# A change to a kernel

A Trainium2 kernel in raw Bass. Each change is traced through the code before it is run; then its result is given, and at the end why.

## The inputs

From the reference program:

~~~python
kernel_name = 'mk_decoder_preln_d2_seqx_r8_595d64'
~~~

The reference program's inputs, by name, type and shape:

~~~text
x: float32 [8, 128, 256]
ctx_2048: float32 [8, 128, 256]
L0_attn_w_f: float32 [256, 256]
L0_attn_w_i: float32 [256, 256]
L0_attn_w_v: float32 [256, 256]
L0_attn_w_q: float32 [256, 256]
L0_attn_w_ro: float32 [256, 256]
L0_attn_w_aux: float32 [256, 256]
L0_attn_w_up: float32 [256, 256]
L0_attn_w_gate: float32 [256, 256]
L0_attn_w_down: float32 [256, 256]
L0_attn_init_state: float32 [256]
L0_xattn_wq: float32 [256, 256]
L0_xattn_bq: float32 [256]
L0_xattn_wkv: float32 [512, 256]
L0_xattn_bkv: float32 [512]
L0_xattn_wp: float32 [256, 256]
L0_xattn_bp: float32 [256]
L0_ffn_gate_w: float32 [32, 256]
L0_ffn_bias_corr: float32 [32]
L0_ffn_up_w: float32 [32, 128, 256]
L0_ffn_down_w: float32 [32, 256, 128]
L0_ffn_shared_up_w: float32 [512, 256]
L0_ffn_shared_down_w: float32 [256, 512]
L1_attn_wq: float32 [256, 256]
L1_attn_wk: float32 [128, 256]
L1_attn_wv: float32 [128, 256]
L1_attn_wo: float32 [256, 256]
L1_xattn_w: float32 [256]
L1_xattn_u: float32 [256]
L1_ffn_weight: int8 [256, 256]
L1_ffn_w_scale: float32 [256, 1]
L1_ffn_bias: float32 [256]
~~~

## The kernel

This version passes the check below. Parts that the changes do not touch are left out, as marked.

~~~python
from contextlib import ExitStack
import numpy as np
import concourse.bass as bass
from concourse import mybir
F32 = mybir.dt.float32
F32R = mybir.dt.float32r
BF16 = mybir.dt.bfloat16
F16 = mybir.dt.float16
U32 = mybir.dt.uint32
I8 = mybir.dt.int8
I32 = mybir.dt.int32
ALU = mybir.AluOpType
ACT = mybir.ActivationFunctionType
AX = mybir.AxisListType
P = 128
BATCH, SEQ, D = 8, 128, 256
KC = D // P
TOK = BATCH * SEQ
PAIRS = BATCH // 2
HEADS, HD = 16, 16
GROUPS = 4
CH = HEADS // GROUPS
VC = HD + 1
EXPERTS, TOPK, CAP, HID = 32, 4, 128, 128
EGROUPS, KEPT_GROUPS = 8, 4
# ... lines 26 to 33 left out
ATT_SCALE = HD ** -0.5
# ... lines 35 to 37 left out
def build(nc, t):
    ctx = ExitStack()
    with ctx:
        def sb(name, shape, dt=F32):
            return ctx.enter_context(nc.sbuf_tensor(name, shape, dt))
# ... lines 43 to 45 left out
        def views(buffer):
            at = 0
            def take(shape):
                nonlocal at
                size = int(np.prod(shape[1:]))
                part = buffer[:, at:at + size]
                at += size
                names = "abcd"[:len(shape) - 1]
                if len(names) == 1:
                    return part
                return part.rearrange(f"p ({' '.join(names)}) -> p {' '.join(names)}",
                                      **{n: int(k) for n, k in zip(names, shape[1:])})
            return take
        ident = sb("ident", [P, P])
        identb = sb("identb", [P, P], BF16)
# ... lines 61 to 67 stand in the diff
        lower_g = sb("lower_g", [P, EGROUPS, EGROUPS])
        scratch = sb("scratch", [P, 36 * 256])
# ... lines 70 to 83 stand in the diff
        sup = sb("sup", [P, KC, SHARED])
        sdown = sb("sdown", [P, SC, D])
        decay = sb("decay", [P, KC])
        bonus = sb("bonus", [P, KC])
# ... lines 88 to 94 left out
        pickf, beforef = take([P, CH, P]), take([P, P])
# ... lines 96 to 103 left out
        bank = [ctx.enter_context(nc.psum_tensor(f"bank{i}", [P, 512], F32)) for i in range(8)]
        ld = sems("ld", "x const w0 kv0 rows qw l1 moe")
        cst = sems("cst", "ident pick small vones wfb")
        qs = sems("qw", "scale i b T row diag evacT evacrow")
# ... lines 108 to 122 left out
        def dve_norm(v, n, b, out):
            i = n * BATCH + b
            v.wait_ge(LN.rstd, i + 1)
            v.tensor_scalar(out, x_sb[:, b, :], ln_mv[:, i, 0:1], ln_rstd[:, i:i + 1],
                            ALU.subtract, ALU.mult).then_inc(LN.h, 1)
# ... lines 128 to 132 left out
        def dve_quant(v, z, b, src, least, free_q):
            v.tensor_reduce(z.am[:, b:b + 1], src, AX.X, ALU.max, apply_absolute_value=True).then_inc(z.sem.step, 1)
            v.wait_ge(z.sem.step, 4 * b + 1)
            v.tensor_scalar(z.s[:, b:b + 1], z.am[:, b:b + 1], 1.0 / 127.0, least,
                            ALU.mult, ALU.max).then_inc(z.sem.step, 1)
# ... lines 138 to 212 left out
        def dve_a_norm(v, p):
            for i in range(2):
                b = 2 * p + i
                if p >= 2:
                    v.wait_ge(A.hT, p - 1)
                dve_norm(v, 0, b, a_h[:, p % 2, i, :])
        def dve_a(v, p):
            v.wait_ge(A.tv, p + 1)
            v.scalar_tensor_tensor(out=a_av[:], in0=a_tv[:], scalar=1.0, in1=psA(3),
                                   op0=ALU.add, op1=ALU.mult).then_inc(A.av, 1)
            v.wait_ge(A.av, p + 1)
            v.wait_ge(A.ti, p + 1)
            v.scalar_tensor_tensor(out=a_b4[:], in0=a_ti[:], scalar=1.0, in1=a_av[:],
                                   op0=ALU.add, op1=ALU.mult).then_inc(A.b4, 1)
            v.wait_ge(A.b4, p + 1)
            v.wait_ge(A.tf, p + 1)
            for c in range(KC):
                v.scalar_tensor_tensor(out=a_b4[:, c, ::SEQ], in0=a_tf[:, c, ::SEQ], scalar=init4[:, c:c + 1],
                                       in1=a_b4[:, c, ::SEQ], op0=ALU.mult, op1=ALU.add).then_inc(A.fix, 1)
# ... lines 232 to 234 left out
            v.tensor_tensor_scan(a_st[:].rearrange("p c n -> p (c n)"), a_tf[:].rearrange("p c n -> p (c n)"),
                                 a_b4[:].rearrange("p c n -> p (c n)"), 0.0, ALU.mult, ALU.add).then_inc(A.st, 1)
# ... lines 237 to 240 left out
            v.scalar_tensor_tensor(out=a_z[:], in0=psA(4), scalar=0.25, in1=a_st[:],
                                   op0=ALU.mult, op1=ALU.mult).then_inc(A.z, 1)
# ... lines 243 to 245 left out
            v.scalar_tensor_tensor(out=a_r[:], in0=a_tz[:], scalar=1.0, in1=a_z[:],
                                   op0=ALU.add, op1=ALU.mult).then_inc(A.r, 1)
            v.wait_ge(A.tg, p + 1)
            v.scalar_tensor_tensor(out=a_gg[:], in0=a_tg[:], scalar=1.0, in1=psA(5),
                                   op0=ALU.add, op1=ALU.mult).then_inc(A.gg, 1)
            v.wait_ge(A.gg, p + 1)
            v.wait_ge(A.U, p + 1)
            v.tensor_tensor(a_u2[:], a_gg[:], psA(6), ALU.mult).then_inc(A.u2, 1)
        def dve_a_residual(v, p):
            v.wait_ge(A.y, p + 1)
# ... lines 256 to 271 stand in the diff
            return bank[4][:, 0:HEADS * VC].rearrange("p (h d) -> p h d", h=HEADS)
# ... lines 273 to 287 stand in the diff
            if j == 0:
                pe.wait_ge(T.ccT, b + 1)
# ... lines 290 to 300 stand in the diff
            pe.wait_ge(T.pt, n + 1)
            if j == 0:
# ... lines 303 to 317 stand in the diff
            act.wait_ge(T.E, n + 1)
            if n >= 2:
                act.wait_ge(T.O, n - 1)
            act.activation(att.pt[:, n % 2], bank4(2 + j % 2), ACT.Exp, scale=ATT_SCALE).then_inc(T.pt, 1)
        def act_max_t(act, T, b):
            act.wait_ge(T.ccp, b + 1)
# ... lines 324 to 354 stand in the diff
            v.wait_ge(T.rs, b + 1)
            free()
            v.tensor_tensor(att.o[:, b % 2].rearrange("p (h d) -> p h d", h=HEADS), o_bank()[:, :, 0:HD],
                            att.rs[:, :].unsqueeze(2).to_broadcast([P, HEADS, HD]), ALU.mult).then_inc(T.o, 1)
        T = sems("att", ATT_SEMS)
        zq = quant_buffers("zq")
        zo = quant_buffers("zo")
        def pe_b_step(pe, s):
            P_, S_, E_, O_ = (s if s < BATCH else None, s - 1 if 1 <= s <= BATCH else None,
                              s - 2 if 2 <= s < BATCH + 2 else None, s - 3 if s >= 3 else None)
            if P_ is not None:
                b = P_
                pe.wait_ge(zq.sem.q, b + 1)
                if b >= 1:
                    pe.wait_ge(T.v1, b)
# ... lines 370 to 372 left out
                mm.then_inc(T.hTp, 1)
            for j in range(GROUPS):
                if S_ is not None:
                    pe_scores(pe, T, S_, j)
                if E_ is not None:
                    pe_scores_t(pe, T, E_, j)
                    if j >= 1:
                        pe_values(pe, T, E_, j - 1)
# ... lines 381 to 390 stand in the diff
                    if b >= 2:
                        pe.wait_ge(T.ccT, b - 1)
                    for k in range(KC):
                        mm = pe.matmul(bank[7][:, 0:D], att.hTb[:, b % 2, k, :], qwT[:, 0, k, :],
                                       start=(k == 0), stop=(k == KC - 1))
                    mm.then_inc(T.Qp, 1)
                if j == 1:
                    if O_ is not None:
                        b = O_
                        pe.wait_ge(zo.sem.q, b + 1)
                        if P_ is not None:
                            pe.wait_ge(T.q1, P_ + 1)
                        else:
                            pe.wait_ge(T.ccT, min(s - 1, BATCH))
# ... lines 405 to 407 left out
                        mm.then_inc(T.oTp, 1)
                    if P_ is not None:
                        b = P_
                        pe.wait_ge(T.hT, b + 1)
                        for k in range(KC):
                            mm = pe.matmul(bank[6][:, 0:D], ctxT[:, k, b * P:(b + 1) * P], wv0[:, k, :],
                                           start=(k == 0), stop=(k == KC - 1))
                        mm.then_inc(T.Vp, 1)
                if j == 2 and O_ is not None:
                    pe.wait_ge(T.oT, O_ + 1)
                    for k in range(KC):
# ... lines 419 to 431 stand in the diff
                def free():
                    if O_ is not None:
                        pe.wait_ge(T.yt, O_ + 1)
                    elif P_ is not None:
                        pe.wait_ge(T.q1, P_ + 1)
                pe_max_t(pe, T, S_, free)
        def act_b_step(act, s):
            if s < BATCH:
                b = s
                act.wait_ge(T.hTp, b + 1)
                if b >= 2:
                    act.wait_ge(T.Qp, b - 1)
                act.copy(att.hTb[:, b % 2], bank[6][:, 0:P].bitcast(BF16).rearrange("p (k n) -> p k n", k=KC))\
                   .then_inc(T.hT, 1)
# ... lines 446 to 457 stand in the diff
                    if b >= 1:
# ... lines 459 to 466 stand in the diff
            if b % 2 == 0:
                v.wait_ge(A.res, b // 2 + 1)
            dve_stats(v, 1, b)
            dve_norm(v, 1, b, att.h[:, b % 2, :])
            v.wait_ge(LN.h, 1 * BATCH + b + 1)
            def free():
                if b >= 2:
                    v.wait_ge(T.hTp, b - 1)
            dve_quant(v, zq, b, att.h[:, b % 2, :], 1e-8, free)
        def dve_b_step(v, s):
            P_, S_, O_ = (s if s < BATCH else None, s - 1 if 1 <= s <= BATCH else None, s - 3 if s >= 3 else None)
            if O_ is not None:
# ... lines 479 to 481 left out
                def free():
                    if b >= 2:
                        v.wait_ge(T.oTp, b - 1)
                dve_quant(v, zo, b, att.o[:, b % 2], 1e-8, free)
            for j in range(GROUPS):
                if S_ is not None:
                    dve_rowmax(v, T, S_, j)
# ... lines 489 to 501 stand in the diff
                    b = P_
                    v.wait_ge(T.Vp, b + 1)
                    if b >= 3:
                        v.wait_ge(T.O, GROUPS * (b - 2))
                    v.tensor_tensor(att.v1[:, b % 3, :, 0:HD], bank[6][:, 0:D].rearrange("p (h d) -> p h d", h=HEADS),
                                    bv.rearrange("p (h d) -> p h d", h=HEADS), ALU.add).then_inc(T.v1, 1)
                if O_ is not None and j == 2:
                    b = O_
                    v.wait_ge(T.y, b + 1)
                    if b >= 1:
                        v.wait_ge(T.res, b)
                    v.scalar_tensor_tensor(out=att.y[:], in0=bank[7][:, 0:D], scalar=zo.s[:, b:b + 1],
                                           in1=qw_row[:, 1, :], op0=ALU.mult, op1=ALU.mult).then_inc(T.yt, 1)
# ... lines 515 to 524 stand in the diff
            if s < BATCH:
# ... lines 526 to 542 stand in the diff
                      "xT xTs up hr h2 dn ye acc "
                      "in0 in1 in2 in3 out0 out1 out2 out3 gat0 gat1")
        h3 = views(h3_flat)([P, BATCH, D])
        hT3 = views(hT3_flat)([P, KC, TOK])
# ... lines 547 to 560 left out
        c_w4, c_p4, c_ok, c_wv, c_drop, c_row = (sb(f"c_{n}", [P, BATCH, TOPK]) for n in "w4 p4 ok wv drop row".split())
# ... lines 562 to 578 left out
        def pe_c(pe):
            for b in range(BATCH):
                pe.wait_ge(LN.h, 2 * BATCH + b + 1)
                if b >= 2:
                    pe.wait_ge(C.hT, b - 1)
                else:
                    pe.wait_ge(T.nm, GROUPS * BATCH)
                for k in range(KC):
                    mm = pe.transpose(bank[b % 2][:, k * P:(k + 1) * P], h3[:, b, k * P:(k + 1) * P], ident[:, :])
                mm.then_inc(C.hTp, 1)
            for b in range(BATCH):
                pe.wait_ge(C.hT, b + 1)
                if b == 0:
                    pe.wait_ge(T.pt, GROUPS * BATCH)
# ... lines 593 to 771 left out
        def dve_c_combine(v, b):
# ... lines 773 to 775 left out
            for k in range(TOPK):
                v.scalar_tensor_tensor(out=x_sb[:, b, :], in0=g_y[:, b % 2, k, :], scalar=c_wv[:, b, k:k + 1],
                                       in1=x_sb[:, b, :], op0=ALU.mult, op1=ALU.add).then_inc(C.acc, 1)
                v.wait_ge(C.acc, TOPK * b + k + 1)
        def pool_c_scatter(g):
            g.wait_ge(C.srow, 1)
            g.wait_ge(C.zeroed, 16 * 4)
            for b in range(BATCH):
                for k in range(TOPK):
                    g.indirect_dma_start(xe_dram, bass.IndirectOffsetOnAxis(ap=c_srow[:, b, k:k + 1], axis=0),
                                         h3[:, b, :], None, bounds_check=EXPERTS * CAP - 1, oob_is_err=False)\
                     .then_inc(C.scat, 16)
        def pool_c_gather(g, b):
# ... lines 789 to 795 left out
            for k in range(TOPK):
                g.indirect_dma_start(g_y[:, b % 2, k, :], None, ye_dram,
                                     bass.IndirectOffsetOnAxis(ap=c_grow[:, b, k:k + 1], axis=0),
                                     bounds_check=EXPERTS * CAP - 1, oob_is_err=False).then_inc(gat[b % 2], 16)
        def pe_d_step(pe, s):
            P_, S_, E_, O_ = (s if s < BATCH else None, s - 1 if 1 <= s <= BATCH else None,
                              s - 2 if 2 <= s < BATCH + 2 else None, s - 3 if s >= 3 else None)
            if P_ is not None:
                b = P_ + BATCH
                pe.wait_ge(LN.h, 2 * BATCH + b + 1)
                if b >= 1:
                    pe.wait_ge(T.v1, b)
                for k in range(KC):
                    mm = pe.transpose(bank[6][:, k * P:(k + 1) * P], att.h[:, b % 2, k * P:(k + 1) * P], ident[:, :])
                mm.then_inc(T.hTp, 1)
            for j in range(GROUPS):
                if S_ is not None:
                    pe_scores(pe, T, S_ + BATCH, j)
                if E_ is not None:
                    pe_scores_t(pe, T, E_ + BATCH, j)
                    if j >= 1:
                        pe_values(pe, T, E_ + BATCH, j - 1)
                if j == 0 and P_ is not None:
# ... lines 819 to 828 stand in the diff
                    if O_ is not None:
                        b = O_ + BATCH
                        pe.wait_ge(T.o, b + 1)
                        if S_ is not None or s - 2 < BATCH:
                            pe.wait_ge(T.ccT, BATCH + min(s - 1, BATCH))
                        for k in range(KC):
                            mm = pe.transpose(bank[7][:, k * P:(k + 1) * P], att.o[:, b % 2, k * P:(k + 1) * P],
                                              ident[:, :])
                        mm.then_inc(T.oTp, 1)
                    if P_ is not None:
                        b = P_ + BATCH
                        for k in range(KC):
                            mm = pe.matmul(bank[6][:, 0:D], att.hT[:, b % 2, k, :], wv1[:, k, :],
                                           start=(k == 0), stop=(k == KC - 1))
                        mm.then_inc(T.Vp, 1)
                if j == 2 and O_ is not None:
                    pe.wait_ge(T.oT, O_ + BATCH + 1)
                    for k in range(KC):
# ... lines 847 to 860 stand in the diff
                def free():
                    if O_ is not None:
                        pe.wait_ge(T.res, O_ + BATCH + 1)
                pe_max_t(pe, T, S_ + BATCH, free)
        def act_d_step(act, s):
            if s < BATCH:
                b = s + BATCH
                act.wait_ge(T.hTp, b + 1)
                if b >= 2:
                    act.wait_ge(T.QT, b - 1)
                act.copy(att.hT[:, b % 2], bank[6][:, 0:D].rearrange("p (k n) -> p k n", k=KC)).then_inc(T.hT, 1)
            for j in range(GROUPS):
                if 2 <= s < BATCH + 2:
                    act_exp(act, T, s - 2 + BATCH, j)
                if j == 0 and s < BATCH:
                    b = s + BATCH
# ... lines 877 to 891 stand in the diff
            dve_stats(v, 3, b)
            v.wait_ge(T.hTp, BATCH + b - 1)
            dve_norm(v, 3, b, att.h[:, b % 2, :])
        def dve_d_step(v, s):
            P_, S_, O_ = (s if s < BATCH else None, s - 1 if 1 <= s <= BATCH else None, s - 3 if s >= 3 else None)
            if O_ is not None:
                b = O_ + BATCH
                def free():
                    if b >= 2:
                        v.wait_ge(T.oTp, b - 1)
                dve_attended(v, T, b, free)
# ... lines 903 to 915 stand in the diff
                    if b >= 3:
                        v.wait_ge(T.O, GROUPS * (b - 2))
                    v.tensor_copy(att.v1[:, b % 3, :, 0:HD], bank[6][:, 0:D].rearrange("p (h d) -> p h d", h=HEADS))\
                     .then_inc(T.v1, 1)
                if O_ is not None and j == 2:
# ... lines 921 to 930 stand in the diff
        E = sems("e", "hTp kT e ma mb a1 e1 a2 e2 ov kv p q x2 num den rd y yTp res zero")
        take = views(scratch)
        f_h = take([P, 2, 2, D])
# ... lines 934 to 941 left out
        def pe_e_in(pe, p):
# ... lines 943 to 947 left out
            else:
                pe.wait_ge(T.nm, 2 * GROUPS * BATCH)
            for i in range(2):
                for k in range(KC):
                    mm = pe.transpose(e_bank(0)[:, k, i, :], f_h[:, p % 2, i, k * P:(k + 1) * P], ident[:, :])
            mm.then_inc(E.hTp, 1)
        def pe_e_out(pe, p):
            pe.wait_ge(E.y, p + 1)
            if p >= 1:
                pe.wait_ge(E.res, p)
            for i in range(2):
                for k in range(KC):
                    mm = pe.transpose(bank[1][:, i * D + k * P:i * D + (k + 1) * P], f_x3[:, k, i, :], ident[:, :])
            mm.then_inc(E.yTp, 1)
        def act_e(act, p):
            act.wait_ge(E.hTp, p + 1)
            if p >= 1:
                act.wait_ge(E.e, p)
            act.copy(f_kT[:], e_bank(0)).then_inc(E.kT, 1)
# ... lines 967 to 1036 left out
        def dve_e_residual(v, p):
            v.wait_ge(E.yTp, p + 1)
            v.tensor_tensor(x_sb[:, 2 * p:2 * p + 2, :], x_sb[:, 2 * p:2 * p + 2, :],
                            bank[1][:, :].rearrange("p (i n) -> p i n", i=2), ALU.add).then_inc(E.res, 1)
        F = sems("f", "hTp hT y t1 t2 res out")
# ... lines 1042 to 1046 left out
        def pe_f(pe, b):
            pe.wait_ge(zq.sem.q, BATCH + b + 1)
            if b >= 2:
                pe.wait_ge(F.hT, b - 1)
# ... lines 1051 to 1053 left out
            mm.then_inc(F.hTp, 1)
            pe.wait_ge(F.hT, b + 1)
# ... lines 1056 to 1061 left out
        def act_f(act, b):
            act.wait_ge(F.hTp, b + 1)
            if b >= 2:
                act.wait_ge(F.y, b - 1)
            act.copy(g_hT[:, b % 2], bank[2 + b % 2][:, 0:P].bitcast(BF16).rearrange("p (k n) -> p k n", k=KC))\
               .then_inc(F.hT, 1)
        def dve_f_in(v, b):
# ... lines 1069 to 1071 left out
            def free():
                if b >= 2:
                    v.wait_ge(F.hTp, b - 1)
            dve_quant(v, zq, BATCH + b, g_h[:, b % 2, :], 1e-7 / 127.0, free)
        def dve_f_out(v, b):
            v.wait_ge(F.y, b + 1)
            v.scalar_tensor_tensor(out=g_t1[:, b % 2, :], in0=bank[4 + b % 2][:, 0:D], scalar=zq.s[:, BATCH + b:BATCH + b + 1],
                                   in1=wscale, op0=ALU.mult, op1=ALU.mult).then_inc(F.t1, 1)
            v.wait_ge(F.t1, b + 1)
            v.tensor_tensor(g_t2[:, b % 2, :], g_t1[:, b % 2, :], fbias, ALU.add).then_inc(F.t2, 1)
            v.wait_ge(F.t2, b + 1)
            v.tensor_tensor(g_o[:, b, :], x_sb[:, b, :], g_t2[:, b % 2, :], ALU.add).then_inc(F.res, 1)
# ... lines 1084 to 1086 left out
        def _(sp):
            for b in range(0, BATCH, 2):
                sp.dma_start(x_sb[:, b:b + 2, :], t["x"][b:b + 2].rearrange("b p d -> p b d")).then_inc(ld.x, 16)
            sp.dma_start(ident[:, :], t["ident"]).then_inc(ld.const, 16)
            sp.dma_start(half_pow[:, :], t["half_pow"]).then_inc(ld.const, 16)
# ... lines 1092 to 1109 stand in the diff
                sp.dma_start(dst[:], t[name]).then_inc(ld.l1, 16)
            for dst, name in ((decay, "decay"), (bonus, "bonus")):
                sp.dma_start(dst[:, :], t[name]).then_inc(ld.l1, 16)
            sp.wait_ge(cst.small, 1)
            for i in range(4):
                n = EXPERTS * CAP // 4
                sp.dma_start(xe_dram[i * n:(i + 1) * n, :].rearrange("(p r) d -> p (r d)", p=P),
                             zrow[:, :].unsqueeze(1).to_broadcast([P, n * D // P // 1024, 1024])
                             ).then_inc(C.zeroed, 16)
            for e in range(RING):
                sp.dma_start(e_w[:, e, :], t["we"][e]).then_inc(e_in[e], 16)
            sp.wait_ge(C.scat, 16 * BATCH * TOPK)
            for e in range(EXPERTS + 2):
                if e < EXPERTS:
                    if e >= RING:
                        sp.wait_ge(C.xT, e - RING + 1)
                    sp.dma_start(e_x[:, e % RING, :], xe_dram[e * CAP:(e + 1) * CAP, :]).then_inc(e_in[e % RING], 16)
                if e >= 2:
                    n = e - 2
                    sp.wait_ge(C.ye, n + 1)
                    sp.dma_start(ye_dram[n * CAP:(n + 1) * CAP, :], e_y[:, n % RING, :]).then_inc(e_out[n % RING], 16)
                    if n + RING < EXPERTS:
                        sp.dma_start(e_w[:, n % RING, :], t["we"][n + RING]).then_inc(e_in[n % RING], 16)
            for b in range(BATCH):
                sp.wait_ge(F.res, b + 1)
                sp.dma_start(t["out"][b], g_o[:, b, :]).then_inc(F.out, 16)
            sp.wait_ge(F.out, 16 * BATCH)
        @block.gpsimd
        def _(g):
            g.wait_ge(ld.const, 48)
# ... lines 1140 to 1146 stand in the diff
                pool_rstd(g, 2, b)
            pool_c_scatter(g)
            pool_c_gather(g, 0)
            for b in range(BATCH):
# ... lines 1151 to 1154 left out
                for b in range(BATCH):
                    pool_rstd(g, n, b)
        @block.vector
        def _(v):
# ... lines 1159 to 1164 stand in the diff
            v.wait_ge(ld.const, 48)
            v.tensor_scalar(init4[:, :], init4[:, :], 4.0, None, ALU.mult).then_inc(A.init4, 1)
            dve_a_norm(v, 0)
            v.wait_ge(ld.qw, 16)
            qf = qw[:].rearrange("p w c n -> p (w c) n")
            v.tensor_reduce(qw_s[:].rearrange("p w c -> p (w c)"), qf, AX.X, ALU.max,
                            apply_absolute_value=True).then_inc(qs.scale, 1)
            v.wait_ge(qs.scale, 1)
            v.tensor_scalar(qw_s[:], qw_s[:], 1.0 / 127.0, 1e-8, ALU.mult, ALU.max).then_inc(qs.scale, 1)
# ... lines 1174 to 1180 stand in the diff
                                ALU.mult, ALU.add).then_inc(qs.i, 1)
                v.tensor_scalar(qw_diag[:, n, :], ident[:, :], qw_s[:].rearrange("p w c -> p (w c)")[:, n:n + 1],
                                None, ALU.mult).then_inc(qs.diag, 1)
            v.wait_ge(qs.i, 2 * KC)
            v.tensor_scalar(qw_b[:], qw_i[:], -ROUND, None, ALU.add).then_inc(qs.b, 1)
            v.tensor_copy(identb[:, :], ident[:, :]).then_inc(cst.ident, 1)
            v.tensor_copy(onesb[:, :], ones[:, :]).then_inc(cst.ident, 1)
            v.tensor_copy(before[:, :], beforef[:, :]).then_inc(cst.ident, 1)
            v.tensor_copy(pick[:], pickf[:]).then_inc(cst.pick, 1)
            v.wait_ge(A.init4, 1)
            for p in range(PAIRS):
                if p + 1 < PAIRS:
                    dve_a_norm(v, p + 1)
# ... lines 1194 to 1201 stand in the diff
            for b in range(BATCH):
                v.wait_ge(T.res, b + 1)
                dve_stats(v, 2, b)
                dve_norm(v, 2, b, h3[:, b, :])
# ... lines 1206 to 1210 left out
            v.wait_ge(ld.l1, 16 * 7)
            v.tensor_copy(wfb[:].rearrange("p k n -> p (k n)"),
                          wf8[:].rearrange("p k n -> p (k n)").bitcast(I8)).then_inc(cst.wfb, 1)
# ... lines 1214 to 1224 left out
            v.wait_ge(T.res, 2 * BATCH)
# ... lines 1226 to 1231 left out
            for b in range(BATCH):
                if b % 2 == 0:
                    v.wait_ge(E.res, b // 2 + 1)
# ... lines 1235 to 1239 left out
        def _(act):
            act.wait_ge(ld.const, 48)
            act.wait_ge(qs.T, 1)
            for w in range(2):
                act.copy(qwT[:, w], bank[1 + w][:, 0:2 * P].bitcast(BF16).rearrange("p (k n) -> p k n", k=KC))\
                   .then_inc(qs.evacT, 1)
            act.wait_ge(qs.row, 1)
            act.copy(qw_row[:].rearrange("p w n -> p (w n)"), bank[3][:, :]).then_inc(qs.evacrow, 1)
# ... lines 1248 to 1263 left out
        def _(pe):
            pe.wait_ge(qs.b, 1)
            pe.wait_ge(cst.ident, 3)
            pe.wait_ge(ld.const, 48)
# ... lines 1268 to 1274 left out
            for n in range(2 * KC):
                mm = pe.matmul(bank[3][:, n * P:(n + 1) * P], ones[:, :], qw_diag[:, n, :], start=True, stop=True)
            mm.then_inc(qs.row, 1)
# ... lines 1278 to 1280 left out
            pe.wait_ge(ld.w0, 16)
            for p in range(PAIRS):
                pe_a_project(pe, p)
                if p + 1 < PAIRS:
# ... lines 1285 to 1291 stand in the diff
            pe.wait_ge(ld.moe, 48)
            pe_c(pe)
            pe_c_up(pe, 0)
            pe_c_down(pe, 0)
# ... lines 1296 to 1310 left out
            pe.wait_ge(ld.l1, 16 * 7)
            for s in range(LAST):
                pe_d_step(pe, s)
            pe.wait_ge(T.pt, 2 * GROUPS * BATCH)
# ... lines 1315 to 1320 left out
            pe.wait_ge(cst.wfb, 1)
            for b in range(BATCH):
                pe_f(pe, b)
def _layouts(a):
    def chunked(w):
        w = np.asarray(w)
# ... lines 1327 to 1367 stand in the diff
        "lower_g": np.tile(np.tril(np.ones((EGROUPS, EGROUPS), np.float32), -1), (P, 1, 1)),
    }
    return {k: np.ascontiguousarray(v) for k, v in out.items()}
def kernel(**inputs):
# ... lines 1372 to 1375 left out
    t = {n: nc.dram_tensor(f"in_{n}", a.shape, mybir.dt.from_np(a.dtype), kind="ExternalInput").ap()
# ... lines 1377 to 1381 left out
~~~

## The check

Each version is built for the chip and then run in the instruction-level simulator with its race detector on. The run must end, and the outputs must be finite and agree with the reference within bounds. A version can fail by a data race, a semaphore race, a deadlock, NaN or inf, wrong values, a read of memory that it has not written, or a refusal by the build. The simulator fills memory that was never written with NaN and refuses most reads of bytes that still belong to an earlier tile.

## Change 1, to the kernel above

~~~diff
--- before.py
+++ after.py
@@ -61,7 +61,7 @@
         ones = sb("ones", [P, P])
         onesb = sb("onesb", [P, P], BF16)
         before = sb("before", [P, P], BF16)
-        lo_rows = sb("lo_rows", [P, 1])
+        parity = sb("parity", [P, 2])
         pick = sb("pick", [P, CH, P], F32R)
         half_pow = sb("half_pow", [P, BATCH])
         iota_e = sb("iota_e", [P, EXPERTS])
@@ -70,14 +70,15 @@
         w0_flat = sb("w0", [P, KC * len(L0_MATS) * D])
         w0 = w0_flat[:, :].rearrange("p (k m n) -> p k m n", k=KC, m=len(L0_MATS))
         init4 = sb("init4", [P, KC])
-        wk0 = sb("wk0", [P, KC, 2 * D])
+        wk0 = sb("wk0", [P, KC, D])
         wv0 = sb("wv0", [P, KC, D])
-        bk0 = sb("bk0", [P, CH])
-        rows = sb("rows", [P, 5, D])
-        bq, bv, bp, wscale, fbias = (rows[:, i, :] for i in range(5))
+        bk0, bq0 = sb("bk0", [P, KC]), sb("bq0", [P, KC])
+        bqm = sb("bqm", [P, 2, KC])
+        rows = sb("rows", [P, 4, D])
+        bv, bp, wscale, fbias = (rows[:, i, :] for i in range(4))
         rbias = sb("rbias", [P, EXPERTS])
-        wq1 = sb("wq1", [P, KC, 2 * D])
-        wk1 = sb("wk1", [P, KC, 2 * D])
+        wq1 = sb("wq1", [P, KC, D])
+        wk1 = sb("wk1", [P, KC, D])
         wv1 = sb("wv1", [P, KC, D])
         wo1 = sb("wo1", [P, KC, D])
         gate = sb("gate", [P, KC, EXPERTS])
@@ -256,16 +257,18 @@
             v.scalar_tensor_tensor(out=x_sb[:, 2 * p:2 * p + 2, :], in0=psA(7), scalar=0.5,
                                    in1=x_sb[:, 2 * p:2 * p + 2, :], op0=ALU.mult, op1=ALU.add).then_inc(A.res, 1)
         att = named(
-            qr=sb("t_qr", [P, CH, P], F32R), qd=sb("t_qd", [P, 2, CH, P], F32R),
-            kf=sb("t_kf", [P, CH, P]), kr=sb("t_kr", [P, 3, CH, P], F32R), kl=sb("t_kl", [P, 3, CH, P], F32R),
-            v1=sb("t_v1", [P, 3, HEADS, VC]), nm=sb("t_nm", [P, HEADS]),
-            cc=sb("t_cc", [P, GROUPS, 2, HEADS], F32R), ccT=sb("t_ccT", [P, P], F32R),
+            kf=sb("t_kf", [P, 3, KC, P]), qm=sb("t_qm", [P, 2, KC, 2, P]),
+            v1=sb("t_v1", [P, 3, HEADS, VC]),
+            cc=sb("t_cc", [P, 2, GROUPS, 32]), ccT=sb("t_ccT", [P, P], F32R),
             pt=sb("t_pt", [P, 2, CH, P]), rs=sb("t_rs", [P, HEADS]), o=sb("t_o", [P, 2, D]),
             hT=sb("t_hT", [P, 2, KC, P]), hTb=sb("t_hTb", [P, 2, KC, P], BF16),
             oT=sb("t_oT", [P, KC, P]), oTb=sb("t_oTb", [P, KC, P], BF16), h=sb("t_h", [P, 2, D]),
-            q1=sb("t_q1", [P, D]), q2=sb("t_q2", [P, 2 * D]), y=sb("t_y", [P, D]))
-        ATT_SEMS = ("hTp hT K kf kr kl Vp v1 Qp q1 q2 QT qr qd S nm chi clo ccp ccT E pt O rs o "
-                    "oTp oT y yt xb res")
+            q1=sb("t_q1", [P, D]), y=sb("t_y", [P, D]))
+        ATT_SEMS = "hTp hT K kf Vp v1 Qp q1 QT qm S nm ccp ccT E pt O rs o oTp oT y yt xb res"
+        def head(j, i):
+            return 8 * (i // 2) + 2 * j + i % 2
+        def kbank(n):
+            return bank[n][:, 0:D].rearrange("p (c n) -> p c n", c=KC)
         def bank4(n):
             return bank[n][:, :].rearrange("p (c n) -> p c n", c=CH)
         def o_bank():
@@ -273,15 +276,13 @@
         def pe_scores(pe, T, b, j):
             g, n = slice(32 * j, 32 * j + 32), GROUPS * b + j
             if j == 0:
-                pe.wait_ge(T.qd, b + 1)
-                pe.wait_ge(T.kl, b + 1)
-                pe.wait_ge(T.kr, b + 1)
+                pe.wait_ge(T.qm, 2 * (b + 1))
+                pe.wait_ge(T.kf, b + 1)
             if n >= 2:
                 pe.wait_ge(T.nm, n - 1)
-            for c in range(CH):
-                q = att.qd[g, b % 2, c, :]
-                pe.matmul(bank4(j % 2)[:, c, :], q, att.kr[g, b % 3, c, :], start=True, stop=False)
-                mm = pe.matmul(bank4(j % 2)[:, c, :], q, att.kl[g, b % 3, c, :], start=False, stop=True)
+            for i in range(CH):
+                mm = pe.matmul(bank4(j % 2)[:, i, :], att.qm[g, b % 2, i // 2, i % 2, :], att.kf[g, b % 3, i // 2, :],
+                               start=True, stop=True)
             mm.then_inc(T.S, 1)
         def pe_scores_t(pe, T, b, j):
             g, n = slice(32 * j, 32 * j + 32), GROUPS * b + j
@@ -290,11 +291,12 @@
             if n >= 2:
                 pe.wait_ge(T.pt, n - 1)
             out = bank4(2 + j % 2)
-            for c in range(CH):
-                q = att.qd[g, b % 2, c, :]
-                pe.matmul(out[:, c, :], att.kr[g, b % 3, c, :], q, start=True, stop=False)
-                pe.matmul(out[:, c, :], att.kl[g, b % 3, c, :], q, start=False, stop=False)
-                mm = pe.matmul(out[:, c, :], pick[g, c, :], att.ccT[g, :], start=False, stop=True)
+            for c in range(KC):
+                for i in (2 * c, 2 * c + 1):
+                    pe.matmul(out[:, i, :], pick[g, i, :], att.ccT[g, :], start=(i % 2 == 0), stop=False,
+                              skip_group_check=True)
+                mm = pe.matmul(out[:, 2 * c:2 * c + 2, :], att.kf[g, b % 3, c, :], att.qm[g, b % 2, c, :, :],
+                               start=False, stop=True, skip_group_check=True)
             mm.then_inc(T.E, 1)
         def pe_values(pe, T, b, j):
             n = GROUPS * b + j
@@ -303,15 +305,15 @@
                 pe.wait_ge(T.v1, b + 1)
                 if b >= 1:
                     pe.wait_ge(T.o, b)
-            for c in range(CH):
-                h = GROUPS * c + j
-                mm = pe.matmul(o_bank()[:, h, :], att.pt[:, n % 2, c, :], att.v1[:, b % 3, h, :],
+            for i in range(CH):
+                h = head(j, i)
+                mm = pe.matmul(o_bank()[:, h, :], att.pt[:, n % 2, i, :], att.v1[:, b % 3, h, :],
                                start=True, stop=True)
             mm.then_inc(T.O, 1)
         def pe_max_t(pe, T, b, bank_free):
-            pe.wait_ge(T.clo, b + 1)
+            pe.wait_ge(T.nm, GROUPS * (b + 1))
             bank_free()
-            pe.transpose(bank[7][:, 0:P], att.cc[:].rearrange("p g s h -> p (g s h)").bitcast(F32),
+            pe.transpose(bank[7][:, 0:P], att.cc[:, b % 2].rearrange("p g h -> p (g h)"),
                          ident[:, :]).then_inc(T.ccp, 1)
         def act_exp(act, T, b, j):
             n = GROUPS * b + j
@@ -324,31 +326,12 @@
             if b >= 1:
                 act.wait_ge(T.E, GROUPS * b)
             act.copy(att.ccT[:, :], bank[7][:, 0:P]).then_inc(T.ccT, 1)
-        def act_qr(act, T, b):
-            act.wait_ge(T.QT, b + 1)
-            if b >= 1:
-                act.wait_ge(T.qd, b)
-            act.copy(att.qr[:], bank4(5)).then_inc(T.qr, 1)
-        def dve_qd(v, T, b):
-            v.wait_ge(T.qr, b + 1)
-            if b >= 2:
-                v.wait_ge(T.E, GROUPS * (b - 1))
-            v.scalar_tensor_tensor(out=att.qd[:, b % 2], in0=att.qr[:].bitcast(F32), scalar=lo_rows[:, 0:1],
-                                   in1=bank4(5), op0=ALU.mult, op1=ALU.add).then_inc(T.qd, 1)
         def dve_rowmax(v, T, b, j):
             n = GROUPS * b + j
             v.wait_ge(T.S, n + 1)
-            if j == 0 and b >= 1:
-                v.wait_ge(T.clo, b)
-            v.tensor_reduce(att.nm[:, j::GROUPS], bank4(j % 2), AX.X, ALU.max, negate=True).then_inc(T.nm, 1)
-        def dve_split_max(v, T, b):
-            v.wait_ge(T.nm, GROUPS * (b + 1))
-            if b >= 1:
-                v.wait_ge(T.ccp, b)
-            nm = att.nm[:, :].unsqueeze(1).to_broadcast([P, GROUPS, HEADS])
-            v.tensor_copy(att.cc[:, :, 0, :], nm).then_inc(T.chi, 1)
-            v.wait_ge(T.chi, b + 1)
-            v.tensor_tensor(att.cc[:, :, 1, :], nm, att.cc[:, :, 0, :].bitcast(F32), ALU.subtract).then_inc(T.clo, 1)
+            if j == 0 and b >= 2:
+                v.wait_ge(T.ccp, b - 1)
+            v.tensor_reduce(att.cc[:, b % 2, j, 0:CH], bank4(j % 2), AX.X, ALU.max, negate=True).then_inc(T.nm, 1)
         def dve_attended(v, T, b, free):
             v.wait_ge(T.O, GROUPS * (b + 1))
             v.reciprocal(att.rs[:, :], o_bank()[:, :, HD]).then_inc(T.rs, 1)
@@ -381,10 +364,10 @@
                 if j == 0 and P_ is not None:
                     b = P_
                     if b >= 1:
-                        pe.wait_ge(T.qd, b)
-                    for c in range(CH):
+                        pe.wait_ge(T.qm, 2 * b)
+                    for c in range(KC):
                         for k in range(KC):
-                            mm = pe.matmul(bank4(5)[:, c, :], wk0[:, k, c * P:(c + 1) * P],
+                            mm = pe.matmul(kbank(5)[:, c, :], wk0[:, k, c * P:(c + 1) * P],
                                            ctxT[:, k, b * P:(b + 1) * P], start=(k == 0), stop=(k == KC - 1))
                     mm.then_inc(T.K, 1)
                     pe.wait_ge(T.hT, b + 1)
@@ -419,13 +402,13 @@
                         mm = pe.matmul(bank[7][:, 0:D], att.oTb[:, k, :], qwT[:, 1, k, :],
                                        start=(k == 0), stop=(k == KC - 1))
                     mm.then_inc(T.y, 1)
-            if P_ is not None:
-                b = P_
-                pe.wait_ge(T.q2, b + 1)
-                pe.wait_ge(T.kf, b + 1)
-                for c in range(CH):
-                    mm = pe.transpose(bank4(5)[:, c, :], att.q2[:, c * P:(c + 1) * P], ident[:, :])
-                mm.then_inc(T.QT, 1)
+                if j == 2 and P_ is not None:
+                    b = P_
+                    pe.wait_ge(T.q1, b + 1)
+                    pe.wait_ge(T.kf, b + 1)
+                    for c in range(KC):
+                        mm = pe.transpose(kbank(5)[:, c, :], att.q1[:, c * P:(c + 1) * P], ident[:, :])
+                    mm.then_inc(T.QT, 1)
             if E_ is not None:
                 pe_values(pe, T, E_, GROUPS - 1)
             if S_ is not None:
@@ -446,12 +429,6 @@
             for j in range(GROUPS):
                 if 2 <= s < BATCH + 2:
                     act_exp(act, T, s - 2, j)
-                if j == 0 and s < BATCH:
-                    b = s
-                    act.wait_ge(T.kf, b + 1)
-                    if b >= 3:
-                        act.wait_ge(T.E, GROUPS * (b - 2))
-                    act.copy(att.kr[:, b % 3], att.kf[:]).then_inc(T.kr, 1)
                 if j == 1 and s >= 3:
                     b = s - 3
                     act.wait_ge(T.oTp, b + 1)
@@ -459,8 +436,6 @@
                         act.wait_ge(T.y, b)
                     act.copy(att.oTb[:], bank[7][:, 0:P].bitcast(BF16).rearrange("p (k n) -> p k n", k=KC))\
                        .then_inc(T.oT, 1)
-            if s < BATCH:
-                act_qr(act, T, s)
             if 1 <= s <= BATCH:
                 act_max_t(act, T, s - 1)
         def dve_b_prep(v, b):
@@ -489,13 +464,13 @@
                 if P_ is not None and j == 0:
                     b = P_
                     v.wait_ge(T.K, b + 1)
-                    if b >= 1:
-                        v.wait_ge(T.kl, b)
-                    v.tensor_tensor(att.kf[:], bank4(5), bk0[:, :].unsqueeze(2).to_broadcast([P, CH, P]),
+                    if b >= 3:
+                        v.wait_ge(T.E, GROUPS * (b - 2))
+                    v.tensor_tensor(att.kf[:, b % 3], kbank(5), bk0[:, :].unsqueeze(2).to_broadcast([P, KC, P]),
                                     ALU.add).then_inc(T.kf, 1)
                     v.wait_ge(T.Qp, b + 1)
                     if b >= 1:
-                        v.wait_ge(T.q2, b)
+                        v.wait_ge(T.QT, b)
                     v.scalar_tensor_tensor(out=att.q1[:], in0=bank[7][:, 0:D], scalar=zq.s[:, b:b + 1],
                                            in1=qw_row[:, 0, :], op0=ALU.mult, op1=ALU.mult).then_inc(T.q1, 1)
                 if P_ is not None and j == 1:
@@ -515,10 +490,15 @@
                     v.wait_ge(T.yt, b + 1)
                     v.wait_ge(T.xb, b + 1)
                     v.tensor_tensor(x_sb[:, b, :], x_sb[:, b, :], att.y[:], ALU.add).then_inc(T.res, 1)
-            if S_ is not None:
-                dve_split_max(v, T, S_)
-            if P_ is not None:
-                dve_qd(v, T, P_)
+                if P_ is not None and j == 2:
+                    b = P_
+                    v.wait_ge(T.QT, b + 1)
+                    if b >= 2:
+                        v.wait_ge(T.E, GROUPS * (b - 1))
+                    for i in range(2):
+                        v.scalar_tensor_tensor(out=att.qm[:, b % 2, :, i, :], in0=kbank(5), scalar=parity[:, i:i + 1],
+                                               in1=bqm[:, i, :].unsqueeze(2).to_broadcast([P, KC, P]),
+                                               op0=ALU.mult, op1=ALU.add).then_inc(T.qm, 1)
             if s + 1 < BATCH:
                 dve_b_prep(v, s + 1)
         def pool_b_step(g, s):
@@ -526,17 +506,6 @@
                 b = s
                 g.wait_ge(LN.h, 1 * BATCH + b + 1)
                 g.tensor_tensor(x_sb[:, b, :], x_sb[:, b, :], bp, ALU.add).then_inc(T.xb, 1)
-                g.wait_ge(T.kr, b + 1)
-                if b >= 3:
-                    g.wait_ge(T.E, GROUPS * (b - 2))
-                g.tensor_tensor(att.kl[:, b % 3], att.kf[:], att.kr[:, b % 3].bitcast(F32), ALU.subtract)\
-                 .then_inc(T.kl, 1)
-                g.wait_ge(T.q1, b + 1)
-                if b >= 1:
-                    g.wait_ge(T.QT, b)
-                twice = lambda a: a.rearrange("p (h d) -> p h d", h=HEADS).unsqueeze(2).to_broadcast([P, HEADS, 2, HD])
-                g.tensor_tensor(att.q2[:].rearrange("p (h s d) -> p h s d", h=HEADS, s=2), twice(att.q1[:]), twice(bq),
-                                ALU.add).then_inc(T.q2, 1)
             if s + 1 < BATCH:
                 pool_rstd(g, 1, s + 1)
         C = sems("c", "hTp hT lg ex route top idx sel pos srow grow zeroed scat sup_ rel sq sdn shy "
@@ -819,10 +788,10 @@
                     b = P_ + BATCH
                     pe.wait_ge(T.hT, b + 1)
                     if b >= 1:
-                        pe.wait_ge(T.qd, b)
-                    for c in range(CH):
+                        pe.wait_ge(T.qm, 2 * b)
+                    for c in range(KC):
                         for k in range(KC):
-                            mm = pe.matmul(bank4(5)[:, c, :], wk1[:, k, c * P:(c + 1) * P], att.hT[:, b % 2, k, :],
+                            mm = pe.matmul(kbank(5)[:, c, :], wk1[:, k, c * P:(c + 1) * P], att.hT[:, b % 2, k, :],
                                            start=(k == 0), stop=(k == KC - 1))
                     mm.then_inc(T.K, 1)
                 if j == 1:
@@ -847,14 +816,14 @@
                         mm = pe.matmul(bank[7][:, 0:D], att.oT[:, k, :], wo1[:, k, :],
                                        start=(k == 0), stop=(k == KC - 1))
                     mm.then_inc(T.y, 1)
-            if P_ is not None:
-                b = P_ + BATCH
-                pe.wait_ge(T.kl, b + 1)
-                for c in range(CH):
-                    for k in range(KC):
-                        mm = pe.matmul(bank4(5)[:, c, :], wq1[:, k, c * P:(c + 1) * P], att.hT[:, b % 2, k, :],
-                                       start=(k == 0), stop=(k == KC - 1))
-                mm.then_inc(T.QT, 1)
+                if j == 2 and P_ is not None:
+                    b = P_ + BATCH
+                    pe.wait_ge(T.kf, b + 1)
+                    for c in range(KC):
+                        for k in range(KC):
+                            mm = pe.matmul(kbank(5)[:, c, :], wq1[:, k, c * P:(c + 1) * P], att.hT[:, b % 2, k, :],
+                                           start=(k == 0), stop=(k == KC - 1))
+                    mm.then_inc(T.QT, 1)
             if E_ is not None:
                 pe_values(pe, T, E_ + BATCH, GROUPS - 1)
             if S_ is not None:
@@ -877,15 +846,13 @@
                     act.wait_ge(T.K, b + 1)
                     if b >= 3:
                         act.wait_ge(T.E, GROUPS * (b - 2))
-                    act.copy(att.kr[:, b % 3], bank4(5)).then_inc(T.kr, 1)
+                    act.copy(att.kf[:, b % 3], kbank(5)).then_inc(T.kf, 1)
                 if j == 1 and s >= 3:
                     b = s - 3 + BATCH
                     act.wait_ge(T.oTp, b + 1)
                     if b >= 1:
                         act.wait_ge(T.y, b)
                     act.copy(att.oT[:], bank[7][:, 0:D].rearrange("p (k n) -> p k n", k=KC)).then_inc(T.oT, 1)
-            if s < BATCH:
-                act_qr(act, T, s + BATCH)
             if 1 <= s <= BATCH:
                 act_max_t(act, T, s - 1 + BATCH)
         def dve_d_prep(v, b):
@@ -903,13 +870,6 @@
             for j in range(GROUPS):
                 if S_ is not None:
                     dve_rowmax(v, T, S_ + BATCH, j)
-                if P_ is not None and j == 0:
-                    b = P_ + BATCH
-                    v.wait_ge(T.kr, b + 1)
-                    if b >= 3:
-                        v.wait_ge(T.E, GROUPS * (b - 2))
-                    v.tensor_tensor(att.kl[:, b % 3], bank4(5), att.kr[:, b % 3].bitcast(F32), ALU.subtract)\
-                     .then_inc(T.kl, 1)
                 if P_ is not None and j == 1:
                     b = P_ + BATCH
                     v.wait_ge(T.Vp, b + 1)
@@ -921,10 +881,14 @@
                     b = O_ + BATCH
                     v.wait_ge(T.y, b + 1)
                     v.tensor_tensor(x_sb[:, b - BATCH, :], x_sb[:, b - BATCH, :], bank[7][:, 0:D], ALU.add).then_inc(T.res, 1)
-            if S_ is not None:
-                dve_split_max(v, T, S_ + BATCH)
-            if P_ is not None:
-                dve_qd(v, T, P_ + BATCH)
+                if P_ is not None and j == 2:
+                    b = P_ + BATCH
+                    v.wait_ge(T.QT, b + 1)
+                    if b >= 2:
+                        v.wait_ge(T.E, GROUPS * (b - 1))
+                    for i in range(2):
+                        v.tensor_scalar(att.qm[:, b % 2, :, i, :], kbank(5), parity[:, i:i + 1], None,
+                                        ALU.mult).then_inc(T.qm, 1)
             if s + 1 < BATCH:
                 dve_c_combine(v, s + 1)
                 dve_d_prep(v, s + 1)
@@ -1092,18 +1056,19 @@
             sp.dma_start(init4[:, :], t["init"]).then_inc(ld.const, 16)
             sp.dma_start(w0[:], t["w0"]).then_inc(ld.w0, 16)
             sp.dma_start(qw[:], t["qw"]).then_inc(ld.qw, 16)
-            for dst, name in ((ones, "ones"), (beforef, "before"), (lo_rows, "lo_rows"),
+            for dst, name in ((ones, "ones"), (beforef, "before"), (parity, "parity"),
                               (iota_e, "iota_e")):
                 sp.dma_start(dst[:, :], t[name]).then_inc(ld.rows, 16)
             for dst, name in ((pickf, "pick"), (lower_g, "lower_g")):
                 sp.dma_start(dst[:], t[name]).then_inc(ld.rows, 16)
-            for i, name in enumerate(("bq", "bv", "bp", "wscale", "fbias")):
+            for i, name in enumerate(("bv", "bp", "wscale", "fbias")):
                 sp.dma_start(rows[:, i, :], t[name].to_broadcast([P, D])).then_inc(ld.rows, 16)
             sp.dma_start(rbias[:, :], t["rbias"].to_broadcast([P, EXPERTS])).then_inc(ld.rows, 16)
             sp.dma_start(ctxT[:], t["ctxT"]).then_inc(ld.kv0, 16)
             sp.dma_start(wk0[:], t["wk0"]).then_inc(ld.kv0, 16)
             sp.dma_start(wv0[:], t["wv0"]).then_inc(ld.kv0, 16)
             sp.dma_start(bk0[:, :], t["bk0"]).then_inc(ld.kv0, 16)
+            sp.dma_start(bq0[:, :], t["bq0"]).then_inc(ld.kv0, 16)
             for dst, name in ((gate, "gate"), (sup, "sup"), (sdown, "sdown")):
                 sp.dma_start(dst[:], t[name]).then_inc(ld.moe, 16)
             for dst, name in ((wq1, "wq1"), (wk1, "wk1"), (wv1, "wv1"), (wo1, "wo1"), (wf8, "wf8")):
@@ -1140,7 +1105,7 @@
             for b in range(BATCH):
                 pool_rstd(g, 0, b)
             pool_rstd(g, 1, 0)
-            g.wait_ge(ld.rows, 16 * 12)
+            g.wait_ge(ld.rows, 16 * 11)
             for s in range(BATCH):
                 pool_b_step(g, s)
             for b in range(BATCH):
@@ -1159,6 +1124,7 @@
             v.memset(zrow[:, :], 0.0).then_inc(cst.small, 1)
             for b in range(3):
                 v.memset(att.v1[:, b, :, HD], 1.0).then_inc(cst.vones, 1)
+            v.memset(att.cc[:], 0.0).then_inc(cst.vones, 1)
             v.wait_ge(ld.x, 16 * PAIRS)
             for b in range(BATCH):
                 dve_stats(v, 0, b)
@@ -1174,7 +1140,7 @@
             v.wait_ge(qs.scale, 2)
             v.reciprocal(qw_r[:], qw_s[:]).then_inc(qs.scale, 1)
             v.wait_ge(qs.scale, 3)
-            v.wait_ge(ld.rows, 16 * 12)
+            v.wait_ge(ld.rows, 16 * 11)
             for n in range(2 * KC):
                 v.tensor_scalar(qw_i[:].rearrange("p w c n -> p (w c) n")[:, n, :], qf[:, n, :],
                                 qw_r[:].rearrange("p w c -> p (w c)")[:, n:n + 1], ROUND,
@@ -1194,8 +1160,11 @@
                 dve_a(v, p)
                 dve_a_residual(v, p)
             v.wait_ge(qs.evacrow, 1)
-            v.wait_ge(ld.kv0, 64)
-            v.wait_ge(cst.vones, 3)
+            v.wait_ge(ld.kv0, 80)
+            v.wait_ge(cst.vones, 4)
+            for i in range(2):
+                v.tensor_scalar(bqm[:, i, :], bq0[:, :], parity[:, i:i + 1], None, ALU.mult).then_inc(cst.vones, 1)
+            v.wait_ge(cst.vones, 6)
             dve_b_prep(v, 0)
             for s in range(LAST):
                 dve_b_step(v, s)
@@ -1285,7 +1254,7 @@
                     pe_a_transpose(pe, p + 1)
                 pe_a_down(pe, p)
             pe.wait_ge(A.res, PAIRS)
-            pe.wait_ge(ld.kv0, 64)
+            pe.wait_ge(ld.kv0, 80)
             pe.wait_ge(cst.pick, 1)
             for s in range(LAST):
                 pe_b_step(pe, s)
@@ -1327,41 +1296,36 @@
         return np.ascontiguousarray(w.reshape(w.shape[0] // P, P, w.shape[1]).transpose(1, 0, 2))
     def column(v):
         return np.ascontiguousarray(np.asarray(v).reshape(-1, P).T)
-    def per_head(w, repeat=1):
-        w = np.asarray(w)
-        w = w.reshape((HEADS // repeat, 1, HD) + w.shape[1:])
-        w = np.repeat(np.repeat(w, repeat, axis=0), 2, axis=1)
-        return w.reshape((2 * D,) + w.shape[3:])
     l0 = [np.asarray(a[f"L0_attn_{n}"]) for n in L0_MATS]
     wkv, bkv = np.asarray(a["L0_xattn_wkv"]), np.asarray(a["L0_xattn_bkv"])
     qw = np.stack([np.asarray(a["L0_xattn_wq"]), np.asarray(a["L0_xattn_wp"])])
     up = np.asarray(a["L0_ffn_up_w"]).transpose(0, 2, 1).reshape(EXPERTS, KC, P, HID).transpose(0, 2, 1, 3)
     down = np.asarray(a["L0_ffn_down_w"]).transpose(0, 2, 1)
-    wv1 = np.repeat(np.asarray(a["L1_attn_wv"]).reshape(HEADS // 2, 1, HD, D), 2, axis=1).reshape(D, D)
     row = lambda n: np.asarray(a[n]).reshape(1, -1)
     r = np.arange(P)
-    pick = ((r[:, None] % HEADS) == (GROUPS * np.arange(CH)[None, :] + r[:, None] // 32))
+    pick = (r[:, None] % 32) == np.arange(CH)[None, :]
+    heads_of = lambda w: np.repeat(np.asarray(w).reshape(HEADS // 2, 1, HD, D), 2, axis=1).reshape(D, D)
     out = {
         "x": np.asarray(a["x"]),
         "w0": chunked(np.concatenate(l0, axis=1)).reshape(P, KC, len(L0_MATS), D),
         "init": column(a["L0_attn_init_state"]),
         "qw": qw.reshape(2, KC, P, D).transpose(2, 0, 1, 3),
         "ctxT": chunked(np.asarray(a["ctx_2048"]).reshape(TOK, D).T),
-        "wk0": chunked(per_head(wkv[:D]).T), "wv0": chunked(wkv[D:].T),
-        "bk0": column(per_head(bkv[:D])),
-        "bq": row("L0_xattn_bq"), "bv": bkv[D:].reshape(1, D), "bp": row("L0_xattn_bp"),
+        "wk0": chunked(wkv[:D].T), "wv0": chunked(wkv[D:].T),
+        "bk0": column(bkv[:D]), "bq0": column(a["L0_xattn_bq"]),
+        "bv": bkv[D:].reshape(1, D), "bp": row("L0_xattn_bp"),
         "wscale": row("L1_ffn_w_scale"), "fbias": row("L1_ffn_bias"), "rbias": row("L0_ffn_bias_corr"),
         "gate": chunked(np.asarray(a["L0_ffn_gate_w"]).T),
         "sup": chunked(np.asarray(a["L0_ffn_shared_up_w"]).T),
         "sdown": chunked(np.asarray(a["L0_ffn_shared_down_w"]).T),
         "we": np.concatenate([up.reshape(EXPERTS, P, D), down], axis=2),
-        "wq1": chunked(per_head(a["L1_attn_wq"]).T), "wk1": chunked(per_head(a["L1_attn_wk"], 2).T),
-        "wv1": chunked(wv1.T), "wo1": chunked(np.asarray(a["L1_attn_wo"]).T),
+        "wq1": chunked(np.asarray(a["L1_attn_wq"]).T), "wk1": chunked(heads_of(a["L1_attn_wk"]).T),
+        "wv1": chunked(heads_of(a["L1_attn_wv"]).T), "wo1": chunked(np.asarray(a["L1_attn_wo"]).T),
         "wf8": chunked(np.asarray(a["L1_ffn_weight"]).T).view(np.int32),
         "decay": column(a["L1_xattn_w"]), "bonus": column(a["L1_xattn_u"]),
         "ident": np.eye(P, dtype=np.float32), "ones": np.ones((P, P), np.float32),
         "before": (r[:, None] < r[None, :]).astype(np.float32),
-        "lo_rows": np.where(r % 32 >= HD, -1.0, 0.0).astype(np.float32).reshape(P, 1),
+        "parity": ((r[:, None] // HD) % 2 == np.arange(2)[None, :]).astype(np.float32),
         "pick": np.repeat(pick[:, :, None], P, axis=2).astype(np.float32),
         "half_pow": np.full((P, BATCH), -0.5, np.float32),
         "iota_e": np.tile(np.arange(EXPERTS, dtype=np.float32), (P, 1)),
~~~

### Trace

1. Hunks in order.
 - `lo_rows` becomes `parity [P,2]`.
 - `wk0`, `wq1`, `wk1` are halved; `bk0`, `bq0` are `[P,KC]`; `bqm` is new; `rows` has 4 entries.
 - `att`: `kf` (3 slots), `qm` (2 slots) and `cc` (2 slots, 4x32) replace `qr/qd/kr/kl/nm/q2`; `head`, `kbank` are added.
 - `pe_scores`, `pe_scores_t`, `pe_values`, `pe_max_t` are rewritten (banks 0-4, 7).
 - `act_qr`, `dve_qd`, `dve_split_max` are removed; `dve_rowmax` writes `cc`.
 - Steps b and d: K, QT and qm move to bank 5 columns 0-255, with QT and qm at `j == 2`; the Pool work is removed.
 - Loads: `ld.rows` 11, `ld.kv0` 80, `cst.vones` 4 then 6. The host layouts change.

2. Load counts. `ld.rows`: 4 + 2 + 4 + 1 = 11 DMAs, 176, and both printed waits say `16 * 11`. `ld.kv0`: ctxT, wk0, wv0, bk0, bq0 = 5, so 80; the DVE and PE waits say 80. `cst.vones`: three v1 memsets plus the `cc` memset make 4, and two `bqm` writes make 6. `parity` is read after DVE's rows wait, `bq0` after kv0. All new bytes have a writer before their first read.

3. Head layout. Q chunk c puts feature c*128+p on partition p, which is head 8c + p//16. Rows 32j..32j+31 therefore hold heads 8c+2j and 8c+2j+1. `parity[p,i]` is 1 where (p//16)%2 == i, so `qm[:, slot, c, i, :]` keeps one head and zeroes the other 16 rows. `bqm` masks the bias alike, so the masked rows are exactly 0. Contracting 32 rows against the full `kf` then gives one head's score. `head(j,i) = 8*(i//2)+2j+i%2`: j=0,i=0 gives 0; j=1,i=3 gives 11; j=3,i=3 gives 15. All 16 heads occur once. `bk0`, `column(bkv[:D])`, is `[P,2]`. In layer 1, `heads_of` gives 8 heads repeated twice, 256 rows, for both K and V. The algebra agrees.

4. Do the transposed scores lose a partial sum through `start`? In `pe_scores_t`, c=0: i=0 with `start=True` clears the bank's bits and writes columns 0-127. i=1 with start False finds clear bits at 128-255 and overwrites. The kf/qm matmul (N=256) then adds over 0-255, whose bits are set. c=1: i=2 clears the whole bank's bits but not the data, so columns 0-255, already complete, survive. i=3 overwrites 384-511, and the last matmul adds over 256-511. The Trainium skill's PSUM page says `first_mm` clears bits over the 2 KiB bank and a later flagless matmul overwrites where clear. No group is still open at the second clear, and `skip_group_check=True` covers the unstarted odd half.

5. The max term. `cc[:, b%2, j, 0:CH]` receives 4 negated maxima; columns 4-31 are zero from the memset. The transpose gives `ccT[32j+i, q]`. `pick` is `(r % 32) == i`, so contracting group j picks row 32j+i: the right head. Only one F32R copy of the max is now used, not a high and low part. Could this shift values? The same rounded shift reaches every key of a query and the ones column of `v1` sums the same exponentials, so it cancels in the division. Values hold.

6. Slot reuse of `cc`: batch b waits `T.ccp >= b-1`, which covers b-2, the slot's last reader. b=2 waits 1, b=15 waits 14. `pe_max_t` waits `T.nm` at 4(b+1), all four groups.

7. Slot reuse of `kf`: batch b>=3 waits `T.E >= 4*(b-2)`, covering b-3. b=3 waits 4; b=8 on ACT waits 24, through b=5, the holder of slot 2. `qm`: b>=2 waits `4*(b-1)`, through b-2; b=2 waits 4, b=15 waits 56. Plain scores of that batch precede its E on TensorE, whose matmuls complete in program order by the skill's TensorE page. Both are protected.

8. Bank 5. K(b) waits `T.qm >= 2*b`, both qm writes of b-1 (b=1: 2, b=8: 16). kf reads after `T.K`; QT waits `T.kf >= b+1`; qm waits `T.QT >= b+1`. The chain is closed in both phases. `q1` is rewritten only after `T.QT >= b`. In phase d, QT is the last reader of `att.hT` in program order (K at j=0, V at j=1, QT at j=2), so ACT's `T.QT >= b-1` still frees the slot.

9. Deadlock: at step s DVE waits at j=2 for E of batch s-2, whose j=3 part PE issues in the same step. Can PE reach it? PE j=2 needs `q1` and `kf`, both made at j=0, and `T.oT` from ACT. PE j=3 scores with n=4(s-1)+3 need `T.nm >= n-1`, the j=1 row maximum, already issued. E at j=3 needs `T.pt` of j=1, for which ACT needs E of j=1 and O of the previous batch. Neither needs DVE's j=3. E then completes, qm proceeds, rowmax j=3 follows, then `pe_max_t`. First trip s=0: qm has no E wait. s=8: P_ is None, and S_, E_ drain. DVE's own O_ work before qm waits `T.y`, issued by PE before QT. No cycle.

10. Does `T.kf`, raised by DVE in b and ACT in d, race? Eight DVE increments come first; PE's QT(7) waits 8, K(8) follows it on PE, and ACT's ninth follows `T.K`. A wait for 9 has one way to be met. `T.qm` is raised by DVE alone.

11. Removed waits. Pool lost `T.kr`, `T.q1` and their work; its remaining x_sb addition still waits `LN.h` and DVE's residual still waits `T.xb`. ACT lost `act_qr`; `act_max_t` keeps `T.ccp` and `T.E`. Bank 7: oTp waits `T.q1`, `pe_max_t` waits `T.yt` or `T.q1`, Qp waits `T.ccT >= b-1`. At d s=2 E waits `T.ccT` 9 before the second max transpose. References to old names in left-out lines cannot be judged.

12. Operands. `kf` and `qm` are fp32 against fp32; `pick` and `ccT` are F32R against F32R. GpSimd touches no PSUM; each DVE instruction has one PSUM tensor. N=256 fits. SBUF use shrinks.

13. Forecast: nothing found fails. The riskiest access is the mixed start pattern in one bank in `pe_scores_t`, closed by finishing columns 0-255 before the i=2 start; next is qm's mid-step wait on E, closed by PE's j=3 needing only earlier maxima. A pass is expected.

Verdict before the run: it passes the check (chance of passing: 87 in 100).

### Result

The version passed the check.

## Why change 1 passed

A near version produced NaN or inf:

~~~text
NonfiniteError: dt.float32@bank2_set:[[512, 128], [1, 512]]_acted has 519 nonfinite elements, 0.79193115234375%
~~~

From that version to this one:

~~~diff
--- before.py
+++ after.py
@@ -294,5 +294,5 @@
             for c in range(KC):
                 for i in (2 * c, 2 * c + 1):
-                    pe.matmul(out[:, i, :], pick[g, i, :], att.ccT[g, :], start=True, stop=False,
+                    pe.matmul(out[:, i, :], pick[g, i, :], att.ccT[g, :], start=(i % 2 == 0), stop=False,
                               skip_group_check=True)
                 mm = pe.matmul(out[:, 2 * c:2 * c + 2, :], att.kf[g, b % 3, c, :], att.qm[g, b % 2, c, :, :],
~~~

The riskiest place is the shared bank in `pe_scores_t`. In each pair, two N=128 `pick` matmuls lay the negated maxima in `out[:, i, :]`. One N=256 `kf`/`qm` matmul with `start=False` must then add the scores over both halves. The deciding rule is from the PSUM skill page: `first_mm` clears the has_written bits of the whole 2 KiB bank but not its data, and a later matmul without it adds where the bit is set and overwrites where it is clear.

`start=(i % 2 == 0)` satisfies this. The even matmul clears and sets its 128 columns; the odd one finds clear bits, overwrites its own 128 and sets them; the wide matmul then adds over all 256. The clear at i=2 comes after columns 0-255 are finished, so their data stays.

The near version had `start=True` on both. The i=1 start cleared the bits of columns 0-127, and i=3 those of 256-383, so the wide matmul overwrote the maxima there. `ACT.Exp` then received unshifted scores. The message names `bank2` and `_acted`, and `bank4(2 + j % 2)` is bank 2 for even j. 519 of 128 x 512 = 65,536 elements is 0.79%, which fits a likely overflow of only the largest scores. The flag is the only line that differs.

The trace in hindsight. Step 4 decided it: it followed the bits through i=0, i=1, the N=256 add and the i=2 clear, and the near version's run shows that the flag at i=1 matters. Step 13 names the same pattern but cites only the finishing of columns 0-255 before the i=2 start; the other half, `start` False at i=1, stands in step 4. The pass settles, for the simulator, the doubts on the mid-step wait for E in step 9, the single F32R maximum in step 5 and the two raisers of `T.kf` in step 10. Step 11 left old names in left-out lines unjudged; the pass shows none broke the run. A run on the chip: not run.

To carry over. When several matmuls seed parts of one PSUM bank and a wider one then accumulates over them, follow the has_written bits matmul by matmul and check that no `start` falls between a seed and the add that needs it.
